# A change to a kernel

A Trainium2 kernel in raw Bass. Each change is traced through the code before it is run; then its result is given, and at the end why.

## The inputs

From the reference program:

~~~python
kernel_name = 'mk_flamingo_gated_d4_seqx_r8_870fe3'
~~~

The reference program's inputs, by name, type and shape:

~~~text
x: float32 [64, 128, 128]
ctx_1024: float32 [64, 120, 128]
mask_1x1xSxS2_ik1: int32 [1, 1, 128, 120]
g_xattn: float32 [4]
g_ffn: float32 [4]
L0_xattn_Wq: float32 [8, 8]
L0_xattn_Wk: float32 [8, 8]
L0_xattn_Wv: float32 [8, 8]
L0_xattn_Wo: float32 [128, 128]
L0_xattn_bo: float32 [128]
L0_ffn_rW1: float32 [64, 128]
L0_ffn_rb1: float32 [64]
L0_ffn_ln_g: float32 [64]
L0_ffn_ln_b: float32 [64]
L0_ffn_rW2: float32 [8, 64]
L0_ffn_rb2: float32 [8]
L0_ffn_qW: float32 [8, 128, 128]
L0_ffn_qb: float32 [8, 128]
L0_ffn_kW: float32 [8, 128, 128]
L0_ffn_kb: float32 [8, 128]
L0_ffn_vW: float32 [8, 128, 128]
L0_ffn_vb: float32 [8, 128]
L0_ffn_oW: float32 [8, 128, 128]
L0_ffn_ob: float32 [8, 128]
L1_xattn_W_out: float32 [128, 128]
L1_ffn_gate_w: float32 [128, 32]
L1_ffn_gate_b: float32 [32]
L1_ffn_w1: float32 [32, 128, 512]
L1_ffn_b1: float32 [32, 512]
L1_ffn_w2: float32 [32, 512, 128]
L1_ffn_b2: float32 [32, 128]
L2_xattn_Wq: float32 [128, 128]
L2_xattn_Wk: float32 [128, 128]
L2_xattn_Wv: float32 [128, 128]
L2_xattn_Wo: float32 [128, 128]
L2_ffn_gate_w: float32 [128, 8]
L2_ffn_w1: float32 [8, 128, 512]
L2_ffn_w2: float32 [8, 512, 128]
L3_xattn_w_sim: float32 [384]
L3_xattn_b_sim: float32 [1]
L3_xattn_W_qv: float32 [512, 128]
L3_xattn_b_qv: float32 [128]
L3_ffn_Win: float32 [128, 64]
L3_ffn_bin_: float32 [64]
L3_ffn_W1: float32 [64, 16]
L3_ffn_b1: float32 [64, 16]
L3_ffn_W2: float32 [64, 16]
L3_ffn_b2: float32 [64]
L3_ffn_Wout: float32 [64, 128]
L3_ffn_bout: float32 [128]
~~~

## The kernel

This version passes the check below. Parts that the changes do not touch are left out, as marked.

~~~python
from contextlib import ExitStack
import concourse.bass as bass
from concourse import mybir
F32 = mybir.dt.float32
F16 = mybir.dt.float16
BF16 = mybir.dt.bfloat16
U32 = mybir.dt.uint32
ALU = mybir.AluOpType
ACT = mybir.ActivationFunctionType
AX = mybir.AxisListType
P = 128
B = 64
S = 128
D = 128
NC = 120
T = B * S
HEADS = 16
HD = D // HEADS
# ... lines 19 to 23 left out
EPS = 1e-5
# ... lines 25 to 27 left out
TILE = 64
KROWS = TERMS * 2 * HD
MAXROW = KROWS
def strided(ap, offset, dims):
    return bass.AP(tensor=ap.tensor, offset=offset, ap=dims)
STAGES = ('x0', 'f0', 'x1', 'f1', 'x2', 'f2', 'x3', 'f3')
class Core:
    def __init__(self, nc, ctx):
        self.nc, self.ctx, self.names, self.numbers = nc, ctx, {}, set()
        sb = self.sb
        self.x = sb("x", [P, B, D])
        self.xnT = sb("xnT", [P, B * S])
        self.ctxT = sb("ctxT", [P, B * NC])
# ... lines 41 to 46 stand in the diff
        self.mlp_in = sb("mlp_in", [P, M3])
        self.mlp_w = sb("mlp_w", [P, 3 * I3 + 2 + D])
        self.mlp_bias = sb("mlp_bias", [P, D])
    def sb(self, name, shape, dt=F32, ctx=None):
        return (ctx or self.ctx).enter_context(self.nc.sbuf_tensor(self.unique(name), shape, dt))
    def ps(self, name, shape, ctx, dt=F32):
        return ctx.enter_context(self.nc.psum_tensor(self.unique(name), shape, dt))
# ... lines 54 to 56 left out
    def sem(self, name, ctx):
        s = ctx.enter_context(self.nc.semaphore(name))
        self.numbers.add(s.num)
        return s
# ... lines 61 to 63 left out
def load_inputs(nc, core, inp):
    x, ident = core.x, core.ident
    GB = 4
    steps = B // GB
    with ExitStack() as ctx:
# ... lines 69 to 75 stand in the diff
            @block.sync
            def _(sp):
                sp.dma_start(gates[:, 0:4], inp["g_xattn"].partition_broadcast(P)).then_inc(s_g, 16)
# ... lines 79 to 92 stand in the diff
                pool.wait_ge(s_zero, 1)
                pool.affine_select(out=ident[:, :], in_=ident[:, :], compare_op=ALU.not_equal, fill=1.0, base=0,
                                   pattern=[[-1, P]], channel_multiplier=1).then_inc(s_ident, 1)
                pool.wait_ge(s_ident, 1)
                pool.tensor_copy(core.ident_bf[:, :], ident[:, :]).then_inc(s_ident, 1)
                pool.wait_ge(s_ident, 2)
            @block.tensor
            def _(pe):
                pe.wait_ge(s_ident, 1)
                pe.sem_inc(s_out, 2)
# ... lines 103 to 111 left out
            def _(act):
                act.wait_ge(s_g, 32)
                act.activation(core.tanh_g[:, :], gates[:, :], ACT.Tanh).then_inc(s_g, 1)
                act.wait_ge(s_g, 33)
                with act.Fori(0, steps // 2) as it:
                    for par in range(2):
                        g = it * 2 + par
                        act.wait_ge(s_tr, g + 3)
                        act.activation(core.ctxT[:, bass.ds(g * (GB * NC), GB * NC)], pc[par][:, :],
                                       ACT.Copy).then_inc(s_out, 1)
                act.wait_ge(s_out, steps + 2)
def layernorm_transpose(nc, core, name, rows=None):
    x = core.x
    GB = 4
    steps = B // GB
# ... lines 127 to 133 stand in the diff
        KEEP = 2 if rows is None else PER
        xn = [core.sb(f"xn{i}", [P, GB, D], ctx=ctx) for i in range(KEEP)]
        pT = [core.ps(f"pT{i}", [P, GB * S], ctx) for i in range(2)]
        s_st, s_ar, s_std, s_rstd, s_xn_dve, s_xn_act, s_tr, s_out = (
            core.sem(f"{name}_{n}", ctx) for n in ("st", "ar", "std", "rstd", "xn_dve", "xn_act", "tr", "out"))
        s_row = [core.sem(f"{name}_row{i}", ctx) for i in range(KEEP)]
        with nc.Block() as block:
            @block.sync
            def _(sp):
                if rows is not None:
                    for s in s_row:
                        sp.sem_inc(s, 16)
# ... lines 146 to 220 left out
            def _(act):
# ... lines 222 to 225 left out
                def take(g, par):
                    act.wait_ge(s_tr, g + 3)
                    act.activation(core.xnT[:, bass.ds(g * (GB * S), GB * S)], pT[par][:, :],
                                   ACT.Copy).then_inc(s_out, 1)
                def apply(part):
                    act.wait_ge(s_rstd, part * 5 + 5)
                    for k in range(PER):
# ... lines 233 to 236 left out
                        for j in range(2, GB):
                            b = g * GB + j
                            ins = act.activation(xn[k % KEEP][:, j, :], x[:, b, :], ACT.Identity,
                                                 bias=shift[:, bass.ds(b, 1)], scale=core.rstd[:, bass.ds(b, 1)])
                        ins.then_inc(s_xn_act, 1)
                        if not isinstance(g, int) or g > 0:
                            take(g - 1, (k - 1) % 2)
                root(0)
                root(1)
                apply(0)
                with act.Fori(1, PARTS - 1) as part:
                    root(part + 1)
                    apply(part)
# ... lines 250 to 255 stand in the diff
        with nc.Block() as block:
            @block.sync
            def _(sp):
                ov = out.rearrange("b s d -> s b d")
                for g in range(4):
                    sp.dma_start(ov[:, 16 * g:16 * g + 16, :], core.x[:, 16 * g:16 * g + 16, :]).then_inc(s_st, 16)
                sp.wait_ge(s_st, 64)
def head_attention(nc, core, name, wq, wk, wv, wo, scale, mask=None, ctx_keys=True, experts=1, gate=None, coef=None,
# ... lines 264 to 266 left out
    U = B
# ... lines 268 to 271 left out
    N = experts * U
    softmax = not sigmoid
    staged = experts > 1
    krows = KROWS + 1 if softmax and mask is None else KROWS
    x, ident = core.x, core.ident
    with ExitStack() as ctx:
        def sb(n, shape, dt=F32):
            return core.sb(f"{name}_{n}", shape, dt, ctx)
        def sem(n):
            return core.sem(f"{name}_{n}", ctx)
# ... lines 282 to 318 left out
        s_const, s_zero, s_clear, s_ones, s_mask = (sem(n) for n in ("const", "zero", "clear", "ones", "mask"))
# ... lines 320 to 325 left out
            sem(n) for n in ("pv", "v", "score", "max", "mt", "neg", "negd", "st", "prob"))
        s_av, s_o, s_rec, s_norm, s_out, s_upd, s_bias, s_scaled = (
# ... lines 328 to 334 stand in the diff
        FREE = (s_qke, s_qlo, s_klo, s_bounce[0], s_bounce[1], s_pv, s_v, s_max, s_mt, s_neg, s_negd, s_st, s_prob, s_av, s_o,
                s_rec, s_norm, s_out, s_upd)
        def cnt(s, n):
            return n + AHEAD[id(s)]
# ... lines 339 to 370 left out
        with nc.Block() as block:
# ... lines 372 to 717 left out
            def _(dve):
# ... lines 719 to 743 left out
                def invert(u, done, n, i):
                    dve.wait_ge(s_sums[n], done * 32 + 32)
                    dve.wait_ge(s_norm, cnt(s_norm, u - 1))
                    dve.reciprocal(recip[i][:, :], sums[n][:, i, :]).then_inc(s_rec, 1)
                def update(u, k):
                    dve.wait_ge(s_out, cnt(s_out, u + 1))
                    if mask is not None:
                        dve.wait_ge(s_bias, u + 17)
# ... lines 752 to 757 stand in the diff
                        maxima(u, 0, i)
                    if live[6] and softmax:
                        n = (s.j - 6) // 2 % 2
                        invert(u - 6, s.it * 2 + (s.j - 6) // 4, n, i)
                    if s.scores and softmax:
                        maxima(u, 1, i)
                    if live[8]:
# ... lines 765 to 770 stand in the diff
        slot(i, i % unroll, lambda d, i=i: 0 <= i - d < n)
    with eng.Fori(lead // unroll, n // unroll) as it:
        for j in range(unroll):
            slot(it * unroll + j, j, lambda d: True)
# ... lines 775 to 777 left out
    def __init__(self, core, name, ctx, ahead=0):
        self.sem, self.ahead = core.sem(name, ctx), ahead
    def after(self, steps):
        return steps + self.ahead
# ... lines 782 to 785 left out
def project_tokens(nc, core, name, srcT, w, M, dst, bias=None):
    GB = 4
    steps = B // GB
# ... lines 789 to 791 left out
        rows = [core.sb(f"rows{i}", [P, GB * S], ctx=ctx) for i in range(2)]
        ps_r = [core.ps(f"ps_r{i}", [P, GB * S], ctx) for i in range(2)]
        ps_t = [core.ps(f"ps_t{i}", [P, GB * P], ctx) for i in range(2)]
        s_w = core.sem(f"{name}_w", ctx)
        s_mm, s_rows, s_tr, s_out = (Signal(core, f"{name}_{n}", ctx, a) for n, a in
                                     (("mm", 0), ("rows", 2), ("tr", 2), ("out", 2)))
        with nc.Block() as block:
            @block.sync
            def _(sp):
                start_ahead(sp, (s_rows, s_tr, s_out))
                sp.dma_start(w_sb[:, :], w).then_inc(s_w, 16)
                if bias is not None:
                    sp.dma_start(b_sb[:, :], bias).then_inc(s_w, 16)
                sp.wait_ge(s_w, 32 if bias is not None else 16)
# ... lines 806 to 834 left out
            def _(dve):
                def slot(i, j, live):
                    dve.wait_ge(s_tr.sem, s_tr.after(i + 1))
                    dve.tensor_copy(dst[:, bass.ds(i * GB, GB), :],
                                    ps_t[j][:, :].rearrange("p (b m) -> p b m", b=GB)[:, :, 0:M]).then_inc(s_out.sem, 1)
                skewed(dve, steps, 0, 2, slot)
                dve.wait_ge(s_out.sem, s_out.after(steps))
def transpose_tokens(nc, core, name, src, dstT):
    GB = 4
    steps = B // GB
# ... lines 845 to 847 left out
        s_in, s_tr, s_out = (Signal(core, f"{name}_{n}", ctx, a) for n, a in (("in", 0), ("tr", 2), ("out", 2)))
        with nc.Block() as block:
            @block.sync
            def _(sp):
                start_ahead(sp, (s_tr, s_out))
            @block.vector
            def _(dve):
                def slot(i, j, live):
                    dve.wait_ge(s_tr.sem, s_tr.after(i - 1))
                    dve.tensor_copy(tile[j][:, :, :], src[:, bass.ds(i * GB, GB), :]).then_inc(s_in.sem, 1)
                skewed(dve, steps, 0, 2, slot)
            @block.tensor
            def _(pe):
                def slot(i, j, live):
                    pe.wait_ge(s_in.sem, i + 1)
                    pe.wait_ge(s_out.sem, s_out.after(i - 1))
                    for b in range(GB):
                        mm = pe.transpose(ps_t[j][:, b * S:(b + 1) * S], tile[j][:, b, :], core.ident[:, :])
                    mm.then_inc(s_tr.sem, 1)
                skewed(pe, steps, 0, 2, slot)
            @block.scalar
            def _(act):
                def slot(i, j, live):
                    act.wait_ge(s_tr.sem, s_tr.after(i + 1))
                    act.activation(dstT[:, bass.ds(i * (GB * S), GB * S)], ps_t[j][:, :], ACT.Copy).then_inc(s_out.sem, 1)
                skewed(act, steps, 0, 2, slot)
                act.wait_ge(s_out.sem, s_out.after(steps))
def top_two(nc, core, name, logits, E, oh, w, rank=None):
# ... lines 876 to 880 left out
        tmp = core.sb("tmp", [P, B, E], ctx=ctx)
        ex = core.sb("ex", [P, B], ctx=ctx)
        s_desc, s_step, s_exp = (core.sem(f"{name}_{n}", ctx) for n in ("desc", "step", "exp"))
# ... lines 884 to 887 left out
            def _(pool):
                pool.iota(desc_i[:, :], [[-1, E]], base=E, channel_multiplier=0).then_inc(s_desc, 1)
                pool.wait_ge(s_desc, 1)
                pool.tensor_copy(desc[:, :], desc_i[:, :]).then_inc(s_desc, 1)
                pool.wait_ge(s_desc, 2)
# ... lines 893 to 895 left out
                def step(ins):
                    done[0] += 1
                    ins.then_inc(s_step, 1)
                    dve.wait_ge(s_step, done[0])
# ... lines 900 to 916 left out
            def _(act):
                act.wait_ge(s_step, 12)
                act.activation(ex[:, :], top[1][:, :], ACT.Exp).then_inc(s_exp, 1)
# ... lines 920 to 960 left out
                def _(pe):
                    pe.wait_ge(s_rows, 16 * (4 * SETS + SETS * E0 + 1))
                    for i in range(2):
                        pe.matmul(ps_row[i][:, :], one[:, :], bias_rows[:, i * 4:i * 4 + 4, :].rearrange("a e n -> a (e n)"),
                                  start=True, stop=False, skip_group_check=True)
                    for e in range(E0):
                        mm = pe.matmul(ps_row[e // 4][:, e % 4 * D:(e % 4 + 1) * D], value_bias[:, e:e + 1], out_rows[:, e, :],
                                       start=False, stop=True, skip_group_check=True)
                    mm.then_inc(s_fold, 1)
# ... lines 970 to 988 left out
                def _(pool):
                    pool.memset(mhalf[:, :], -0.5).then_inc(s_pow, 1)
                    pool.memset(one[:, :], 1.0).then_inc(s_clear, 1)
                    pool.memset(bias_steps[:, :, :], 0.0).then_inc(s_clear, 1)
                    pool.wait_ge(s_pow, 1)
                    pool.wait_ge(s_step, 7)
                    pool.tensor_tensor(rstd[:, :], tmp[0][:, :], mhalf[:, :], ALU.pow).then_inc(s_pow, 1)
                    pool.wait_ge(s_mlp, 240)
                    pool.tensor_copy(core.mlp_in[:, :], w_in_rep[:, :].rearrange("d (m i) -> d m i", i=I3)[:, :, 0])
# ... lines 998 to 1000 left out
                    def step(ins):
                        done[0] += 1
                        ins.then_inc(s_step, 1)
                        dve.wait_ge(s_step, done[0])
# ... lines 1005 to 1041 left out
        s_step = core.sem(f"{name}_step", ctx)
# ... lines 1043 to 1055 left out
def add_expert_bias(nc, core, name, by_token, bias_steps, s_diag):
    x = core.x
    TILES = B * E0 // P
    PER = P // E0
# ... lines 1060 to 1063 left out
        s_turned, s_gate, s_bias, s_add = (core.sem(f"{name}_{n}", ctx) for n in ("turned", "gate", "bias", "add"))
# ... lines 1065 to 1080 left out
            def _(act):
                act.wait_ge(s_turned, 1)
                act.activation(gate_t[:, :, :].rearrange("p m q -> p (m q)"), ps_t[:, :], ACT.Copy).then_inc(s_gate, 1)
            @block.vector
            def _(dve):
                for m in range(TILES):
                    for n in range(4):
                        dve.wait_ge(s_bias, m * 4 + n + 1)
                        xb = x[:, PER * m + 4 * n:PER * m + 4 * n + 4, :].rearrange("p b d -> p (b d)")
                        dve.tensor_tensor(xb, ps_b[n][:, :], xb, ALU.add).then_inc(s_add, 1)
                dve.wait_ge(s_add, 4 * TILES)
def context_attention(nc, core, name, w_out, scale, coef, mix=None):
    GB = 4
    steps = B // GB
    with ExitStack() as ctx:
# ... lines 1096 to 1103 left out
        by = [core.sb(f"{name}_by{i}", [P, GB], ctx=ctx) for i in range(4)]
        if mix is None:
            w_o = core.sb(f"{name}_w_o", [P, D], ctx=ctx)
        else:
# ... lines 1108 to 1112 left out
            bias = core.sb(f"{name}_bias", [P, D], ctx=ctx)
        ps_s, ps_t, ps_a, ps_o = ([core.ps(f"{name}_{n}{i}", [P, 512], ctx) for i in range(2)]
                                  for n in ("ps_s", "ps_t", "ps_a", "ps_o"))
        s_w, s_small, s_zero = (core.sem(f"{name}_{n}", ctx) for n in ("w", "small", "zero"))
        s_val = [core.sem(f"{name}_val{i}", ctx) for i in range(4)]
        s_query, s_score, s_max, s_exp, s_rec, s_pn, s_tr, s_pt, s_av, s_at, s_out, s_upd = (
# ... lines 1119 to 1124 stand in the diff
            def _(sp):
                start_ahead(sp, (s_query, s_score, s_max, s_exp, s_rec, s_pn, s_tr, s_pt, s_av, s_at, s_out, s_upd,
                                 s_xs, s_wf, s_xa))
                if mix is None:
                    sp.dma_start(w_o[:, :], w_out).then_inc(s_w, 16)
                else:
                    sp.dma_start(w_sim[:, :], mix[0]).then_inc(s_w, 16)
                    sp.dma_start(w4[:, :, :], mix[1]).then_inc(s_w, 16)
                    sp.dma_start(bias[:, :], mix[3].partition_broadcast(P)).then_inc(s_w, 16)
# ... lines 1134 to 1139 left out
                sp.wait_ge(s_w, wdma)
            @block.gpsimd
            def _(pool):
                for i in range(2):
                    pool.memset(probs[i][:, :, :], 0.0).then_inc(s_zero, 1)
                pool.wait_ge(s_zero, 2)
                def slot(i, j, live):
                    if live(2):
# ... lines 1148 to 1156 stand in the diff
                act.wait_ge(s_w, wdma)
                act.wait_ge(s_zero, 2)
                def slot(i, j, live):
                    p = j % 2
                    if live(0):
                        act.wait_ge(s_score.sem, s_score.after(i - 1))
                        src = core.xnT[:, bass.ds(i * (GB * S), GB * S)]
                        if mix is None:
                            ins = act.activation(query[p][:, :], src, ACT.Copy)
                        else:
                            ins = act.activation(query[p][:, :], src, ACT.Identity, bias=w_sim[:, 1:2],
                                                 scale=w_sim[:, 0:1])
# ... lines 1169 to 1235 left out
            def _(dve):
                dve.wait_ge(s_w, wdma)
                def slot(i, j, live):
# ... lines 1239 to 1247 left out
                    if live(1):
# ... lines 1249 to 1251 left out
                        if mix is None:
                            dve.wait_ge(s_upd.sem, s_upd.after(i - 4))
# ... lines 1254 to 1259 left out
                    if live(2) and mix is None:
                        dve.wait_ge(s_av.sem, s_av.after(i - 1))
                        dve.wait_ge(s_out.sem, s_out.after(i - 3))
                        dve.tensor_copy(attT[p][:, :], ps_a[p][:, :]).then_inc(s_at.sem, 1)
                    if live(3):
# ... lines 1265 to 1276 stand in the diff
                            ins = dve.scalar_tensor_tensor(w_first[p][:, b, :], w4[:, 3, :],
                                                           mix[2][:, bass.ds(i * GB + (b - 2 * GB), 1)], w4[:, 0, :],
                                                           ALU.mult, ALU.add)
                        ins.then_inc(s_wf.sem, 1)
                        dve.wait_ge(s_at.sem, s_at.after(i - 1))
                        dve.tensor_tensor(xa[p][:, :], attT[p][:, :],
                                          core.xnT[:, bass.ds(i * (GB * S) - 2 * GB * S, GB * S)], ALU.mult
                                          ).then_inc(s_xa.sem, 1)
# ... lines 1285 to 1295 stand in the diff
    with ExitStack() as ctx:
        own = core.sb("own", [P, B, 1], ctx=ctx)
        best = core.sb("best", [P, P], ctx=ctx)
        wide = nc.dram_tensor(f"{name}_wide", (B, S), F32, kind="Internal").ap()
        project_tokens(nc, core, f"{name}p", core.xnT, w1, 1, own, b_sim)
        with ExitStack() as ictx:
# ... lines 1302 to 1307 left out
            s_w, s_zero, s_tr, s_step, s_store = (core.sem(f"{name}_{n}", ictx) for n in
# ... lines 1309 to 1312 left out
                def _(sp):
                    start_ahead(sp, (s_query, s_score, s_best))
                    sp.dma_start(w[:, :], w_sim).then_inc(s_w, 16)
                    sp.wait_ge(s_w, 16)
                    sp.wait_ge(s_step, 5)
                    sp.dma_start(wide, spreadw[0:B, :]).then_inc(s_store, 16)
                    sp.wait_ge(s_store, 16)
                @block.gpsimd
                def _(pool):
                    pool.memset(best[:, :], 0.0).then_inc(s_zero, 1)
                    pool.wait_ge(s_zero, 1)
# ... lines 1324 to 1372 left out
                def _(sp):
                    start_ahead(sp, (s_prod, s_hc))
                    def slot(i, j, live):
                        sp.wait_ge(s_prod.sem, s_prod.after(i - 1))
                        src = wide[bass.ds(i * GB, GB), :].rearrange("b s -> (b s)").partition_broadcast(P)
                        sp.dma_start(rows[j][:, :], src).then_inc(s_in[j], 16)
                    skewed(sp, steps, 0, 2, slot)
                @block.gpsimd
                def _(pool):
                    def slot(i, j, live):
                        pool.wait_ge(s_in[j], i * 8 + 16 - 8 * j)
                        pool.wait_ge(s_hc.sem, s_hc.after(i - 1))
                        pool.tensor_tensor(prod[j][:, :], rows[j][:, :], core.xnT[:, bass.ds(i * (GB * S), GB * S)],
                                           ALU.mult).then_inc(s_prod.sem, 1)
                    skewed(pool, steps, 0, 2, slot)
                @block.vector
                def _(dve):
                    def slot(i, j, live):
                        dve.wait_ge(s_prod.sem, s_prod.after(i + 1))
                        dve.tensor_reduce(hc[:, bass.ds(i * GB, GB)],
                                          prod[j][:, :].rearrange("p (b s) -> p b s", b=GB), AX.X,
                                          ALU.add).then_inc(s_hc.sem, 1)
                    skewed(dve, steps, 0, 2, slot)
                    dve.wait_ge(s_hc.sem, s_hc.after(steps))
# ... lines 1397 to 1415 left out
def feature_mlps(nc, core, name, inp, coef, out):
    CHUNK, HALF = 1024, 64
    N = B * S // 2 // CHUNK
    PER = CHUNK // S
# ... lines 1420 to 1425 left out
        shift = core.sb("shift", [P, I3], ctx=ctx)
# ... lines 1427 to 1433 left out
        s_diag, s_prep, s_bias, s_s, s_hid, s_byd, s_byp, s_gsb, s_out, s_upd, s_st = (
            core.sem(f"{name}_{n}", ctx) for n in
            ("diag", "prep", "bias", "s", "hid", "byd", "byp", "gsb", "out", "upd", "st"))
# ... lines 1437 to 1559 left out
def dispatch_tables(nc, core, inp, name, E, gate_w, gate_b, tanh_g, high, low, fetch, weight, cap=None, expert=None):
    with ExitStack() as ctx:
# ... lines 1562 to 1571 left out
        before = core.sb("before", [P, P], ctx=ctx)
# ... lines 1573 to 1583 left out
        N, BANKS = B * E, B * E // 512
        ps_b = [core.ps(f"ps_b{i}", [P, 512], ctx) for i in range(BANKS)]
        ps_n = [core.ps(f"ps_n{i}", [P, 512], ctx) for i in range(BANKS)]
        s_c, s_step, s_mm = (core.sem(f"{name}t_{n}", ctx) for n in ("c", "step", "mm"))
# ... lines 1588 to 1591 left out
            def _(sp):
                sp.dma_start(before[:, :], inp["before"]).then_inc(s_c, 16)
                sp.wait_ge(s_c, READY)
            @block.gpsimd
            def _(pool):
                pool.memset(ones[:, :], 1.0).then_inc(s_c, 1)
                if expert is not None:
                    pool.iota(number_i[:, :], [[1, blocks]], base=0, channel_multiplier=0).then_inc(s_number, 1)
                    pool.wait_ge(s_number, 1)
                    pool.tensor_copy(number[:, :], number_i[:, :]).then_inc(s_number, 1)
                    pool.wait_ge(s_number, 2)
            @block.tensor
            def _(pe):
                pe.wait_ge(s_c, READY)
                pe.wait_ge(s_step, 1)
                for i in range(BANKS):
                    cols = slice(i * 512, (i + 1) * 512)
                    pe.matmul(ps_b[i][:, :], before[:, :], chosen[:, cols], start=True, stop=True).then_inc(s_mm, 1)
                    pe.matmul(ps_n[i][:, :], ones[:, :], chosen[:, cols], start=True, stop=True).then_inc(s_mm, 1)
# ... lines 1611 to 1613 left out
                def step(ins):
                    done[0] += 1
                    ins.then_inc(s_step, 1)
                    dve.wait_ge(s_step, done[0])
# ... lines 1618 to 1680 left out
    KEEP = 8
    N = 2 * B
# ... lines 1683 to 1689 left out
        ps = core.ps("ps_place", [P, 512], ctx)
        s_num, s_low, s_even, s_odd, s_mm, s_step = (
            core.sem(f"{name}_{n}", ctx) for n in ("num", "low", "even", "odd", "mm", "step"))
# ... lines 1693 to 1735 left out
def expert_mlps(nc, core, name, inp, x_rows, token, ye):
    CH, FC, HALF = ROWS1 // P, F1 // P, ROWS1 // 2
    with ExitStack() as ctx:
        rows = [[core.sb(f"rows{i}{c}", [P, D], ctx=ctx) for c in range(CH)] for i in range(2)]
        idx = [[core.sb(f"idx{i}{c}", [P, 1], U32, ctx=ctx) for c in range(CH)] for i in range(2)]
# ... lines 1741 to 1750 left out
        s_w = [core.sem(f"{name}_w{i}", ctx) for i in range(4)]
        s_in = core.swdge[0:2]
        s_idx, s_go = (core.sem(f"{name}_{n}", ctx) for n in ("idx", "go"))
        s_st = [core.sem(f"{name}_st{i}", ctx) for i in range(2)]
        s_tr, s_xT, s_h, s_gelu, s_y, s_out = (Signal(core, f"{name}_{n}", ctx, a) for n, a in (
            ("tr", 2), ("xT", 2), ("h", 8), ("gelu", 8), ("y", 4), ("out", 3)))
# ... lines 1757 to 1866 left out
def sparse_experts(nc, core, name, x_rows, token, expert, w1, w2, s_w, ye):
    GB, CH = 4, F2 // P
    steps = expert.shape[1] // GB
    with ExitStack() as ctx:
        rows = [[core.sb(f"rows{i}{c}", [P, D], ctx=ctx) for c in range(GB)] for i in range(2)]
        idx = [[core.sb(f"idx{i}{c}", [P, 1], U32, ctx=ctx) for c in range(GB)] for i in range(2)]
# ... lines 1873 to 1880 left out
        s_idx, s_go, s_w1 = (core.sem(f"{name}_{n}", ctx) for n in ("idx", "go", "w1"))
        s_st = [core.sem(f"{name}_st{i}", ctx) for i in range(2)]
        s_tr, s_xT, s_h, s_rel, s_y, s_out = (Signal(core, f"{name}_{n}", ctx, a) for n, a in (
            ("tr", 2), ("xT", 2), ("h", 8), ("rel", 8), ("y", 4), ("out", 3)))
        with nc.Block() as block:
# ... lines 1886 to 1943 left out
            def _(act):
                def slot(i, j, live):
                    p = j % 2
                    if live(1):
                        act.wait_ge(s_h.sem, s_h.after(i))
                        act.wait_ge(s_y.sem, s_y.after(i - 2))
                        for f in range(CH):
                            act.activation(hid[1 - p][:, f, :], ps_h[f][:, :], ACT.Relu).then_inc(s_rel.sem, 1)
                skewed(act, steps, 1, 2, slot)
            @block.vector
            def _(dve):
# ... lines 1955 to 1961 left out
                def slot(i, j, live):
                    p = j % 2
                    if live(0):
                        dve.wait_ge(s_h.sem, s_h.after(i - 1))
                        for c in range(GB):
                            e = dve.value_load(expert[0:1, bass.ds(i * GB + c, 1)], min_val=0, max_val=E2 - 1)
                            ins = dve.tensor_copy(w1_of[p][c][:, :], w1[:, bass.ds(e, 1), :].rearrange("p a f -> p (a f)"))
# ... lines 1969 to 1978 left out
def gather_outputs(nc, core, name, ye, fetch, weight, s_got):
    GB = 4
    steps = B // GB
    with ExitStack() as ctx:
# ... lines 1983 to 1989 stand in the diff
            def _(sp):
                start_ahead(sp, (s_upd,))
            @block.gpsimd
            def _(pool):
                def slot(i, j, live):
                    pool.wait_ge(s_idx, i + 1)
                    pool.wait_ge(s_upd.sem, s_upd.after(i - 1))
                    pool.sem_inc(s_go, 1)
# ... lines 1998 to 2004 left out
            def _(dve):
                def slot(i, j, live):
                    if live(0):
# ... lines 2008 to 2011 left out
                        for b in range(GB):
                            for k in range(2):
                                ins = dve.tensor_copy(idx[j][b][k][:, :], fetch[:, bass.ds(i * GB + b, 1), k])
                        ins.then_inc(s_idx, 1)
                    if live(1):
                        dve.wait_ge(s_got[1 - j], (i - 1 - (1 - j)) * (GB * 16) + GB * 2 * 16)
                        for k in range(2):
                            if k == 1:
                                dve.wait_ge(s_first, i)
                            for b in range(GB):
                                bb = i * GB + (b - GB)
                                xb = core.x[:, bass.ds(bb, 1), :]
# ... lines 2024 to 2031 stand in the diff
    with ExitStack() as ctx:
        token = core.sb("token", [P, blocks + 2 * ROWS1 // P], U32, ctx)
        fetch = core.sb("fetch", [P, B, 2], U32, ctx)
        weight = [core.sb(f"weight{i}", [P, B], ctx=ctx) for i in range(2)]
        with ExitStack() as fctx:
# ... lines 2037 to 2042 left out
def sparse_feed_forward(nc, core, inp, x_rows):
    blocks = 2 * T // P + E2
    ye = nc.dram_tensor("f2_ye", (blocks * P, D), F32, kind="Internal").ap()
    with ExitStack() as ctx:
# ... lines 2047 to 2050 left out
        with ExitStack() as wctx:
# ... lines 2052 to 2054 left out
            with nc.Block() as block:
                @block.sync
                def _(sp):
                    sp.dma_start(w1[:, :, :], inp["f2_w1"]).then_inc(s_w, 16)
                    sp.dma_start(w2[:, :, :, :], inp["f2_w2"]).then_inc(s_w, 16)
# ... lines 2060 to 2064 left out
            sparse_experts(nc, core, "f2", x_rows, token, expert, w1, w2, s_w, ye)
        gather_outputs(nc, core, "g2", ye, fetch, weight, core.swdge[6:8])
def program(nc, inp, out, stages):
    with ExitStack() as ctx:
        core = Core(nc, ctx)
        core.inp = inp
# ... lines 2071 to 2082 stand in the diff
                table_o = nc.dram_tensor("f0_table_o", (E0 + 1, P, D), F32, kind="Internal").ap()
                layer0_gates(nc, core, inp, gate, table_w, table_o)
                head_attention(nc, core, "f0", table_w, None, None, table_o, scale=float(HD) ** -0.5, ctx_keys=False,
                               experts=E0, gate=gate)
        core.recycle_semaphores()
        if "x1" in stages:
            layernorm_transpose(nc, core, "ln2")
            context_attention(nc, core, "x1", inp["x1_wo"], float(HD) ** -0.5, g[:, 1:2])
        if "f1" in stages:
            x_rows = nc.dram_tensor("f1_rows", (T, D), F32, kind="Internal").ap()
            layernorm_transpose(nc, core, "ln3", x_rows)
# ... lines 2094 to 2116 stand in the diff
def block_diagonal_heads(np, w):
    z = np.zeros((1, D, D), w.dtype)
# ... lines 2119 to 2225 left out
~~~

## The check

Each version is built for the chip and then run in the instruction-level simulator with its race detector on. The run must end, and the outputs must be finite and agree with the reference within bounds. A version can fail by a data race, a semaphore race, a deadlock, NaN or inf, wrong values, a read of memory that it has not written, or a refusal by the build. The simulator fills memory that was never written with NaN and refuses most reads of bytes that still belong to an earlier tile. The race detector takes semaphore waits and drains, with what follows from them, as order. Queue order serves between TensorE's matmuls and transposes, except in the row-tile case below; on another engine it does not order a compute instruction's write after an earlier compute instruction's read, whatever the distance. It also counts as data races, when nothing orders them, two engines on one PSUM bank and 32-partition quadrant, reads included; two matmuls from different row tiles of one tiling mode into one bank and quadrant; and two Pool instructions in which different Q7 cores both read or both write the same 16 partitions, the cores being counted from each operand's start partition. A wait on an engine's compute instruction covers its earlier compute instructions. Most reads of SBUF or PSUM bytes last written under another tensor's name are refused, padding included.

## Change 1, to the kernel above

~~~diff
--- before.py
+++ after.py
@@ -41,6 +41,7 @@
         self.ident = sb("ident", [P, P])
         self.ident_bf = sb("ident_bf", [P, P], BF16)
         self.tanh_g = sb("tanh_g", [P, 8])
+        self.stats = sb("stats", [P, B, 6])
         self.mean = sb("mean", [P, B])
         self.rstd = sb("rstd", [P, B])
         self.swdge = [self.sem(f"swdge{i}", ctx) for i in range(8)]
@@ -69,7 +70,8 @@
         cbuf = [core.sb(f"cbuf{i}", [NC, GB, D], ctx=ctx) for i in range(2)]
         gates = core.sb("gates", [P, 8], ctx=ctx)
         pc = [core.ps(f"pc{i}", [P, GB * NC], ctx) for i in range(2)]
-        s_x, s_g, s_zero, s_ident = (core.sem(n, ctx) for n in ("li_x", "li_g", "li_zero", "li_ident"))
+        s_g, s_zero, s_ident, s_moments = (core.sem(n, ctx) for n in ("li_g", "li_zero", "li_ident", "li_moments"))
+        s_x = [core.sem(f"li_x{i}", ctx) for i in range(2)]
         s_ctx = [core.sem(f"li_ctx{i}", ctx) for i in range(2)]
         s_tr, s_out = (core.sem(n, ctx) for n in ("li_tr", "li_out"))
         with nc.Block() as block:
@@ -79,14 +81,26 @@
                 sp.dma_start(gates[:, 4:8], inp["g_ffn"].partition_broadcast(P)).then_inc(s_g, 16)
                 xv = inp["x"].rearrange("b s d -> s b d")
                 sp.sem_inc(s_tr, 2)
+                sp.sem_inc(s_moments, 2 * GB)
                 with sp.Fori(0, steps // 2) as it:
                     for par in range(2):
                         g = it * 2 + par
                         sp.wait_ge(s_tr, g + 1)
+                        sp.wait_ge(s_moments, g * GB + GB)
                         sp.dma_start(cbuf[par][:, :, :], inp["ctx_1024"][bass.ds(g * GB, GB), :, :]
                                      .rearrange("b s d -> s b d")).then_inc(s_ctx[par], 16)
-                        sp.dma_start(x[:, bass.ds(g * GB, GB), :], xv[:, bass.ds(g * GB, GB), :]).then_inc(s_x, 16)
-                sp.wait_ge(s_x, 16 * steps)
+                        sp.dma_start(x[:, bass.ds(g * GB, GB), :], xv[:, bass.ds(g * GB, GB), :]).then_inc(s_x[par], 16)
+                for par in range(2):
+                    sp.wait_ge(s_x[par], 8 * steps)
+            @block.vector
+            def _(dve):
+                with dve.Fori(0, steps // 2) as it:
+                    for par in range(2):
+                        g = it * 2 + par
+                        dve.wait_ge(s_x[par], it * 16 + 16)
+                        for j in range(GB):
+                            dve.bn_stats(core.stats[:, g * GB + j, :], x[:, g * GB + j, :]).then_inc(s_moments, 1)
+                dve.wait_ge(s_moments, B + 2 * GB)
             @block.gpsimd
             def _(pool):
                 pool.memset(ident[:, :], 0.0).then_inc(s_zero, 1)
@@ -127,7 +141,7 @@
     PARTS = 4
     N, PER = B // PARTS, steps // PARTS
     with ExitStack() as ctx:
-        stats = core.sb("stats", [P, B, 6], ctx=ctx)
+        stats = core.stats
         tmp = [core.sb(f"ln_tmp{i}", [P, B], ctx=ctx) for i in range(3)]
         std = core.sb("ln_std", [P, B], ctx=ctx)
         shift = core.sb("ln_shift", [P, B], ctx=ctx)
@@ -250,6 +264,115 @@
                 apply(PARTS - 1)
                 take(steps - 1, (steps - 1) % 2)
                 act.wait_ge(s_out, steps + 2)
+def normalise_transpose(nc, core, name, rows=None):
+    x, stats, mean, rstd = core.x, core.stats, core.mean, core.rstd
+    GB, KEEP, OWN = 4, 4, 3
+    steps = B // GB
+    turns = steps // KEEP
+    with ExitStack() as ctx:
+        tmp = [core.sb(f"nt_tmp{i}", [P, B], ctx=ctx) for i in range(3)]
+        std = core.sb("nt_std", [P, B], ctx=ctx)
+        shift = core.sb("nt_shift", [P, B], ctx=ctx)
+        xn = [core.sb(f"xn{i}", [P, GB, D], ctx=ctx) for i in range(KEEP)]
+        pT = [core.ps(f"pT{i}", [P, GB * S], ctx) for i in range(2)]
+        s_step, s_var, s_std, s_shift, s_xn_dve, s_xn_act, s_tr, s_out = (
+            core.sem(f"{name}_{n}", ctx) for n in ("step", "var", "std", "shift", "xn_dve", "xn_act", "tr", "out"))
+        s_row = [core.sem(f"{name}_row{i}", ctx) for i in range(KEEP)]
+        with nc.Block() as block:
+            @block.sync
+            def _(sp):
+                if rows is not None:
+                    for s in s_row:
+                        sp.sem_inc(s, 16)
+                    with sp.Fori(0, turns) as turn:
+                        for k in range(KEEP):
+                            g = turn * KEEP + k
+                            sp.wait_ge(s_xn_dve, g + 1)
+                            sp.wait_ge(s_xn_act, g + 1)
+                            sp.dma_start(rows[bass.ds(g * (GB * S), GB * S), :].rearrange("(b s) d -> s b d", b=GB),
+                                         xn[k][:, :, :]).then_inc(s_row[k], 16)
+                    for s in s_row:
+                        sp.wait_ge(s, 16 * turns + 16)
+            @block.vector
+            def _(dve):
+                done = [0]
+                def step(ins):
+                    done[0] += 1
+                    ins.then_inc(s_step, 1)
+                def finished():
+                    dve.wait_ge(s_step, done[0])
+                dve.sem_inc(s_tr, KEEP)
+                me, mo, t = stats[:, :, 1], stats[:, :, 4], [v[:, :] for v in tmp]
+                step(dve.tensor_tensor(t[1], me, mo, ALU.subtract))
+                step(dve.tensor_tensor(t[2], stats[:, :, 2], stats[:, :, 5], ALU.add))
+                step(dve.tensor_tensor(t[0], me, mo, ALU.add))
+                finished()
+                step(dve.scalar_tensor_tensor(t[1], t[1], 0.25, t[1], ALU.mult, ALU.mult))
+                step(dve.tensor_scalar(t[2], t[2], 1.0 / D, EPS, ALU.mult, ALU.add))
+                finished()
+                dve.tensor_tensor(t[1], t[1], t[2], ALU.add).then_inc(s_var, 1)
+                step(dve.tensor_scalar(mean[:, :], t[0], 0.5, None, ALU.mult))
+                dve.wait_ge(s_std, 1)
+                step(dve.reciprocal(rstd[:, :], std[:, :]))
+                finished()
+                step(dve.scalar_tensor_tensor(t[2], rstd[:, :], -0.5, rstd[:, :], ALU.mult, ALU.mult))
+                finished()
+                dve.wait_ge(s_var, 1)
+                step(dve.tensor_tensor(t[2], t[2], t[1], ALU.mult))
+                finished()
+                step(dve.scalar_tensor_tensor(rstd[:, :], t[2], 1.5, rstd[:, :], ALU.add, ALU.mult))
+                finished()
+                dve.scalar_tensor_tensor(shift[:, :], mean[:, :], -1.0, rstd[:, :], ALU.mult, ALU.mult).then_inc(s_shift, 1)
+                with dve.Fori(0, turns) as turn:
+                    for k in range(KEEP):
+                        g = turn * KEEP + k
+                        dve.wait_ge(s_tr, g + 1)
+                        if rows is not None:
+                            dve.wait_ge(s_row[k], turn * 16 + 16)
+                        for j in range(OWN):
+                            b = g * GB + j
+                            ins = dve.tensor_scalar(xn[k][:, j, :], x[:, b, :], mean[:, bass.ds(b, 1)],
+                                                    rstd[:, bass.ds(b, 1)], ALU.subtract, ALU.mult)
+                        ins.then_inc(s_xn_dve, 1)
+            @block.tensor
+            def _(pe):
+                pe.sem_inc(s_out, 2)
+                with pe.Fori(0, turns) as turn:
+                    for k in range(KEEP):
+                        g = turn * KEEP + k
+                        pe.wait_ge(s_xn_dve, g + 1)
+                        pe.wait_ge(s_xn_act, g + 1)
+                        pe.wait_ge(s_out, g + 1)
+                        for j in range(GB):
+                            mm = pe.transpose(pT[k % 2][:, j * S:(j + 1) * S], xn[k][:, j, :], core.ident[:, :])
+                        mm.then_inc(s_tr, 1)
+            @block.scalar
+            def _(act):
+                def apply(g, k, turn):
+                    act.wait_ge(s_tr, g + 1)
+                    if rows is not None:
+                        act.wait_ge(s_row[k], turn * 16 + 16)
+                    for j in range(OWN, GB):
+                        b = g * GB + j
+                        ins = act.activation(xn[k][:, j, :], x[:, b, :], ACT.Identity, bias=shift[:, bass.ds(b, 1)],
+                                             scale=rstd[:, bass.ds(b, 1)])
+                    ins.then_inc(s_xn_act, 1)
+                def take(g, k):
+                    act.wait_ge(s_tr, g + KEEP + 1)
+                    act.activation(core.xnT[:, bass.ds(g * (GB * S), GB * S)], pT[k % 2][:, :], ACT.Copy).then_inc(s_out, 1)
+                act.wait_ge(s_var, 1)
+                act.activation(std[:, :], tmp[1][:, :], ACT.Sqrt).then_inc(s_std, 1)
+                act.wait_ge(s_shift, 1)
+                for k in range(KEEP):
+                    apply(k, k, 0)
+                    if k > 0:
+                        take(k - 1, k - 1)
+                with act.Fori(1, turns) as turn:
+                    for k in range(KEEP):
+                        apply(turn * KEEP + k, k, turn)
+                        take(turn * KEEP + k - 1, (k - 1) % 2)
+                take(steps - 1, 1)
+                act.wait_ge(s_out, steps + 2)
 def store_output(nc, core, out):
     with ExitStack() as ctx:
         s_st = core.sem("so_store", ctx)
@@ -328,7 +451,7 @@
             sem(n) for n in ("av", "o", "rec", "norm", "out", "upd", "bias", "scaled"))
         s_sums = [sem(f"sums{i}") for i in range(2)]
         s_vals = [sem(f"vals{i}") for i in range(2)]
-        s_turn, s_blank = sem("turn"), sem("blank")
+        s_moments, s_turn, s_blank = sem("moments"), sem("turn"), sem("blank")
         AHEAD = {id(s_qke): 2, id(s_qlo): 1, id(s_klo): 1, id(s_bounce[0]): 1, id(s_bounce[1]): 1, id(s_pv): 4, id(s_v): 6, id(s_max): 2,
                  id(s_mt): 2, id(s_neg): 1, id(s_negd): 1, id(s_st): 32, id(s_prob): 9, id(s_av): 8,
                  id(s_o): 4, id(s_rec): 3, id(s_norm): 4, id(s_out): 4, id(s_upd): 8}
@@ -752,6 +875,9 @@
                     xb = x[:, k, :]
                     by = gate[:, bass.ds(u, 1)] if gate is not None else coef
                     dve.scalar_tensor_tensor(xb, ps_out, by, xb, ALU.mult, ALU.add).then_inc(s_upd, 1)
+                    if not staged:
+                        dve.wait_ge(s_upd, cnt(s_upd, u + 1))
+                        dve.bn_stats(core.stats[:, k, :], xb).then_inc(s_moments, 1)
                 def slot(s):
                     u, i, live = s.u, s.odd, s.live
                     if s.scores and softmax:
@@ -765,6 +891,8 @@
                         update(u - 8, s.k)
                 steps(dve, slot)
                 dve.wait_ge(s_upd, cnt(s_upd, N))
+                if not staged:
+                    dve.wait_ge(s_moments, N)
 def skewed(eng, n, depth, unroll, slot):
     lead = -(-depth // unroll) * unroll
     for i in range(lead):
@@ -1119,6 +1247,7 @@
             Signal(core, f"{name}_{n}", ctx, 4) for n in
             ("query", "score", "max", "exp", "rec", "pn", "tr", "pt", "av", "at", "out", "upd"))
         s_xs, s_wf, s_xa = (Signal(core, f"{name}_{n}", ctx, 4) for n in ("xs", "wf", "xa"))
+        s_scaled, s_bias, s_moments = (core.sem(f"{name}_{n}", ctx) for n in ("scaled", "bias", "moments"))
         wdma = 16 * (1 if mix is None else 3)
         with nc.Block() as block:
             @block.sync
@@ -1148,9 +1277,16 @@
                         pool.wait_ge(s_out.sem, s_out.after(i - 3))
                         pool.tensor_tensor(xs[j % 2][:, :], core.xnT[:, bass.ds(i * (GB * S) - 2 * GB * S, GB * S)],
                                            probs_zero(), ALU.add).then_inc(s_xs.sem, 1)
+                    if live(0):
+                        xb = core.x[:, bass.ds(i * GB, GB), :] if not isinstance(i, int) else core.x[:, i * GB:i * GB + GB, :]
+                        pool.tensor_tensor(xb, xb, bias[:, :].unsqueeze(1).to_broadcast([P, GB, D]), ALU.add
+                                           ).then_inc(s_bias, 1)
                 def probs_zero():
                     return strided(probs[0][:, :, :], NC, [[GB * P, P], [0, GB * S // 8], [1, 8]])
                 if mix is not None:
+                    pool.wait_ge(s_w, wdma)
+                    pool.tensor_scalar(bias[:, :], bias[:, :], coef, None, ALU.mult).then_inc(s_scaled, 1)
+                    pool.wait_ge(s_scaled, 1)
                     skewed(pool, steps, 2, 4, slot)
             @block.scalar
             def _(act):
@@ -1265,12 +1401,19 @@
                         dve.wait_ge(s_out.sem, s_out.after(i - 2))
                         if mix is None:
                             dve.wait_ge(s_pn.sem, s_pn.after(i - 2))
+                        else:
+                            dve.wait_ge(s_bias, i - 2)
                         for b in range(GB):
                             xb = core.x[:, bass.ds(i * GB + (b - 3 * GB), 1), :]
                             ins = dve.scalar_tensor_tensor(xb, ps_o[1 - p][:, b * D:(b + 1) * D].unsqueeze(1),
                                                            by[(j - 3) % 4][:, b:b + 1] if mix is None else coef, xb,
                                                            ALU.mult, ALU.add)
                         ins.then_inc(s_upd.sem, 1)
+                        if mix is not None:
+                            dve.wait_ge(s_upd.sem, s_upd.after(i - 2))
+                            for b in range(GB):
+                                bb = i * GB + (b - 3 * GB)
+                                dve.bn_stats(core.stats[:, bb, :], core.x[:, bb, :]).then_inc(s_moments, 1)
                     if live(2) and mix is not None:
                         dve.wait_ge(s_out.sem, s_out.after(i - 3))
                         for b in range(GB):
@@ -1285,11 +1428,7 @@
                 skewed(dve, steps, 3, 4, slot)
                 dve.wait_ge(s_upd.sem, s_upd.after(steps))
                 if mix is not None:
-                    dve.tensor_scalar(bias[:, :], bias[:, :], coef, None, ALU.mult).then_inc(s_upd.sem, 1)
-                    dve.wait_ge(s_upd.sem, s_upd.after(steps + 1))
-                    dve.tensor_tensor(core.x[:, :, :], core.x[:, :, :],
-                                      bias[:, :].unsqueeze(1).to_broadcast([P, B, D]), ALU.add).then_inc(s_upd.sem, 1)
-                    dve.wait_ge(s_upd.sem, s_upd.after(steps + 2))
+                    dve.wait_ge(s_moments, B)
 def best_token_context(nc, core, name, w_sim, w1, b_sim, hc):
     GB = 4
     steps = B // GB
@@ -1983,7 +2122,7 @@
         y = [[[core.sb(f"ga_y{i}{b}{k}", [P, D], ctx=ctx) for k in range(2)] for b in range(GB)] for i in range(2)]
         idx = [[[core.sb(f"ga_idx{i}{b}{k}", [P, 1], U32, ctx=ctx) for k in range(2)] for b in range(GB)]
                for i in range(2)]
-        s_idx, s_first, s_go = (core.sem(f"{name}_{n}", ctx) for n in ("idx", "first", "go"))
+        s_idx, s_first, s_go, s_moments = (core.sem(f"{name}_{n}", ctx) for n in ("idx", "first", "go", "moments"))
         s_upd = Signal(core, f"{name}_upd", ctx, 3)
         with nc.Block() as block:
             @block.sync
@@ -2024,8 +2163,12 @@
                                 ins = dve.scalar_tensor_tensor(xb, y[1 - j][b][k][:, :].unsqueeze(1),
                                                                weight[k][:, bass.ds(bb, 1)], xb, ALU.mult, ALU.add)
                             ins.then_inc(s_first if k == 0 else s_upd.sem, 1)
+                        dve.wait_ge(s_upd.sem, s_upd.after(i))
+                        for b in range(GB):
+                            bb = i * GB + (b - GB)
+                            dve.bn_stats(core.stats[:, bb, :], core.x[:, bb, :]).then_inc(s_moments, 1)
                 skewed(dve, steps, 1, 2, slot)
-                dve.wait_ge(s_upd.sem, s_upd.after(steps))
+                dve.wait_ge(s_moments, B)
 def routed_experts(nc, core, inp, x_rows):
     ye = nc.dram_tensor("f1_ye", (E1 * ROWS1, D), F32, kind="Internal").ap()
     blocks = E1 * ROWS1 // P
@@ -2071,12 +2214,12 @@
         load_inputs(nc, core, inp)
         g = core.tanh_g
         if "x0" in stages:
-            layernorm_transpose(nc, core, "ln0")
+            normalise_transpose(nc, core, "ln0")
             head_attention(nc, core, "x0", inp["x0_wq"], inp["x0_wk"], inp["x0_wv"], inp["x0_wo"],
                            scale=float(D) ** -0.5, mask=inp["mask"], coef=g[:, 0:1])
         core.recycle_semaphores()
         if "f0" in stages:
-            layernorm_transpose(nc, core, "ln1")
+            normalise_transpose(nc, core, "ln1")
             with ExitStack() as fctx:
                 gate = core.sb("gate0", [P, B * E0], ctx=fctx)
                 table_w = nc.dram_tensor("f0_table_w", (E0 + 1, P, 3 * D + 2), F32, kind="Internal").ap()
@@ -2094,23 +2237,23 @@
             routed_experts(nc, core, inp, x_rows)
         core.recycle_semaphores()
         if "x2" in stages:
-            layernorm_transpose(nc, core, "ln4")
+            normalise_transpose(nc, core, "ln4")
             head_attention(nc, core, "x2", inp["x2_wq"], inp["x2_wk"], inp["x2_wv"], inp["x2_wo"],
                            scale=float(HD) ** -0.5, coef=g[:, 2:3], sigmoid=True)
         if "f2" in stages:
             x_rows = nc.dram_tensor("f2_rows", (T, D), F32, kind="Internal").ap()
-            layernorm_transpose(nc, core, "ln5", x_rows)
+            normalise_transpose(nc, core, "ln5", x_rows)
             sparse_feed_forward(nc, core, inp, x_rows)
         core.recycle_semaphores()
         if "x3" in stages:
-            layernorm_transpose(nc, core, "ln6")
+            normalise_transpose(nc, core, "ln6")
             with ExitStack() as fctx:
                 hc = core.sb("hc", [P, B], ctx=fctx)
                 best_token_context(nc, core, "x3b", inp["x3_w_sim"], inp["x3_w1"], inp["x3_b_sim"], hc)
                 context_attention(nc, core, "x3", None, 1.0, g[:, 3:4],
                                   mix=(inp["x3_w_sim"], inp["x3_w4"], hc, inp["x3_b"]))
         if "f3" in stages:
-            layernorm_transpose(nc, core, "ln7")
+            normalise_transpose(nc, core, "ln7")
             feature_mlps(nc, core, "f3", inp, g[:, 7:8], out)
         else:
             store_output(nc, core, out)
~~~

### Trace

1. Hunks in order.
- Core: persistent `stats` [P, 64, 6] fp32.
- load_inputs: `s_x` split in two, new `s_moments`, new vector block writing `core.stats`.
- layernorm_transpose: local `stats` becomes `core.stats`.
- New `normalise_transpose`: tmp x3, std, shift, `xn` x4, `pT` x2, twelve semaphores.
- head_attention: `s_moments`, a wait plus `bn_stats` after each update when not staged, a final wait.
- context_attention: `s_scaled`, `s_bias`, `s_moments`; Pool scales the bias and adds it to x; DVE waits, takes statistics; the old tail add is removed.
- gather_outputs: `s_moments`, wait plus `bn_stats`; the last wait changes.
- program: six calls switch function for ln0, ln1, ln4, ln5, ln6, ln7.

2. Space. `stats` adds 64*6*4 = 1536 bytes per partition outside the layernorms. `xn` is 4 * 2048 = 8192 bytes, where the old form kept 4096 without rows and 8192 with rows (PER = 4). The totals of the attention and MLP scopes sit on left-out lines, so no sum can be formed. PSUM in the new function is two tiles of 4*128*4 = 2048 bytes, one bank each.

3. load_inputs. `sp.sem_inc(s_moments, 2 * GB)` gives 8. SP waits `g * GB + GB`: g=0 needs 4, g=1 needs 8, both met. g=2 needs 12, that is 8 + 4, the statistics of group 0. g=15 needs 64 = 8 + 56, groups 0 to 13. DVE waits `s_x[par] >= it*16+16`. Could two DMAs share `s_x[0]` in flight, so that the wait fills from both? The DMA of g=2 is issued only after group 0's four `bn_stats`, which themselves followed the full 16 of group 0. One transfer per semaphore is in flight, as the Trainium skill's DMA page asks. SP's end wait is 8*16 = 128 = 8 transfers * 16. DVE's end wait is 72 = 64 + 8. SP's advance of 8 precedes any x DMA in SP's order, so no DVE increment precedes it. No cycle: groups 0 and 1 need nothing from DVE, and `s_tr` comes from PE, which does not touch x in the printed lines.

4. Who fills `core.stats` before each reader? ln0: load_inputs, with x loaded and unchanged. ln1: x0's head_attention, experts=1, so `not staged`. ln2 follows f0 (staged, no statistics), but still calls `layernorm_transpose`. ln3 follows x1 with `mix` None, also no statistics, and still the old function. ln4: f1's gather_outputs; its call inside routed_experts is left out, and the printed name `fetch` and the weights point to it. ln5: x2, experts=1. ln6: f2's gather, last in sparse_feed_forward. ln7: x3 with `mix`. The switched set is exactly the set with fresh statistics.

5. Statistics arithmetic in the new function. The mean is (me+mo)*0.5. t1 = 0.25*(me-mo)^2, t2 = (sum of fields 2 and 5)/128 + EPS, and their sum is variance plus eps for two halves of 64. Newton: t2 = -0.5 r^2, times v, then (t2+1.5)*r, which is right. shift = -mean*rstd. DVE gives (x-mean)*rstd and ACT gives x*rstd+shift, the same value.

6. Its DVE hazards. Steps 1 to 3 write t1, t2, t0, and `finished()` waits 3. Steps 4 and 5 are in place on t1 and t2, and the wait is 5. The `s_var` add reads t1, t2 and writes t1. Step 6 reads t0, ready. Step 7 reads std after `s_std` 1, wait 7. Step 8 overwrites t2, which the `s_var` add had read: is that write ordered? The wait for 7 covers earlier DVE instructions, and the add is among them. Step 9 reads t1 after `s_var` 1 and t2 after wait 8. Step 10 updates rstd after 9; shift reads rstd after 10, and mean (step 6) is covered. ACT reads `tmp[1]` after `s_var`; t1 is not written again. ACT reads shift and rstd after `s_shift`, whose instruction covers the rest.

7. Its loop. `s_tr` starts at 4 from DVE, `s_out` at 2 from PE. g=0..3: DVE and ACT waits 1..4 are met. g=4 needs 5, the transposes of g=0, so `xn[0]` is free on both writers. g=15 needs 16 = 4 + 12, transposes 0..11; the slot's previous user is g=11. PE at g=2 waits `s_out` 3, the take of group 0 from `pT[0]`. `take(g)` waits g+5, the transposes of g. In the Fori, k=0 takes group turn*4-1, odd, with (k-1)%2 = 1: the right bank. Bank conflict? PE rewrites `pT[0]` for g=2 only after take(0) completes, and ACT reads it only after all four transposes of g=0, since PE matmuls complete in order.
Deadlock? ACT order is apply(3), take(2), apply(4), take(3). apply(4) needs transpose 0, already done. PE at g=3 needs `s_out` 4, take(1), issued before. At the end, take(15) and `s_out` >= 18 = 16+2. It drains.

8. With rows (ln5). `s_row[k]` starts at 16; turn 0 waits 16, turn 1 waits 32, the store of turn 0. SP issues the store of turn 1 only after both writers passed 32, so one DMA is in flight per semaphore. The end wait is 16*4+16 = 80. SP waits both `s_xn_dve` and `s_xn_act` at g+1. DVE owns rows j=0..2, ACT j=3: disjoint.

9. head_attention. `update(u, k)` increments `s_upd` once; the new wait is `cnt(s_upd, u + 1)` = u+9. For u=0 that is 9 = 8 ahead + this update; for u=63 it is 72, equal to the existing end wait. The DVE read-after-write on xb is therefore ordered, which the Trainium skill's Vector page says the drain alone does not give. `s_moments` reaches 64 = N. Each k has its own six fields. Could the new self-wait close a cycle? It waits only on a DVE instruction already issued. The writer behind `s_bias, u+17` is left out; the update waits for it first.

10. context_attention with mix, Pool. `s_w` >= 48 covers the bias DMA; the in-place scale by coef (`tanh_g`, SBUF [P,1]) is followed by `s_scaled` 1. The bias is then only read, and the old DVE use is gone. skewed(16, 2, 4): lead 4, so i=0..3 are Python ints, i=4..15 registers, then the tail with `live(0)` false. Bias adds total 16. DVE at slot i updates group i-3 and waits `s_bias >= i-2`: i=3 needs 1 (group 0), i=18 needs 16 (group 15). So does DVE's write follow Pool's read and write of the same group? Yes, exactly. Other groups are disjoint bytes. All operands start at partition 0, so each Q7 core keeps its own partitions.

11. Pool cycle check. Pool at slot i waits `s_out.after(i-3)`, that is group i-4 finished, before adding bias for group i. DVE at slot i needs bias i-3, given at Pool slot i-3, which itself needed `s_out` only up to group i-7. No cycle. GpSimd touches no PSUM here. The result x + coef*bias + coef*ps is the old sum in another order, a rounding difference.

12. DVE statistics there. `s_upd.after(i - 2)` = i+2; the update of group i-3 is increment i-2 above 4. It is on the last of four instructions and covers the others. bb = 4i + b - 12: 0..3 at i=3, 60..63 at i=18. `s_moments` is 64 = B at the end, so the removed tail waits are replaced. For x1 these paths are skipped.

13. gather_outputs. At slot i, group i-1 gets its k=1 update, increment i of `s_upd`, which starts at 3: after(i) = i+3 is that update. The statistics read x after both k passes. i=1 reads 0..3, i=16 reads 60..63. The final wait is 64, and the last `bn_stats` already follows the `s_upd` wait for group 15.

14. Forecast. Every count closes on its real value. The riskiest new access is Pool's in-place add on x beside DVE's update of x, closed by `dve.wait_ge(s_bias, i - 2)`. The remaining doubt is space and the semaphore supply, which the left-out lines keep from being summed. A pass is expected.

Verdict before the run: it passes the check (chance of passing: 84 in 100).

### Result

The version passed the check. It also gave the right result on a Trainium2 chip.

## Why change 1 passed

A near version failed with a semaphore race:

~~~text
SemaphoreRace: SP (I-82) increments semaphore 112:li_x0 from 16 to 32 and is not ordered after DVE (I-25265)'s wait for it >= 16, which can be met by SP (I-82) (incremented it to 16) and also by this update: on hardware the wait may pass after either.
~~~

From that version to this one:

~~~diff
--- before.py
+++ after.py
@@ -82,8 +82,10 @@
                 xv = inp["x"].rearrange("b s d -> s b d")
                 sp.sem_inc(s_tr, 2)
+                sp.sem_inc(s_moments, 2 * GB)
                 with sp.Fori(0, steps // 2) as it:
                     for par in range(2):
                         g = it * 2 + par
                         sp.wait_ge(s_tr, g + 1)
+                        sp.wait_ge(s_moments, g * GB + GB)
                         sp.dma_start(cbuf[par][:, :, :], inp["ctx_1024"][bass.ds(g * GB, GB), :, :]
                                      .rearrange("b s d -> s b d")).then_inc(s_ctx[par], 16)
@@ -99,5 +101,5 @@
                         for j in range(GB):
                             dve.bn_stats(core.stats[:, g * GB + j, :], x[:, g * GB + j, :]).then_inc(s_moments, 1)
-                dve.wait_ge(s_moments, B)
+                dve.wait_ge(s_moments, B + 2 * GB)
             @block.gpsimd
             def _(pool):
@@ -1276,10 +1278,10 @@
                         pool.tensor_tensor(xs[j % 2][:, :], core.xnT[:, bass.ds(i * (GB * S) - 2 * GB * S, GB * S)],
                                            probs_zero(), ALU.add).then_inc(s_xs.sem, 1)
-                def probs_zero():
-                    return strided(probs[0][:, :, :], NC, [[GB * P, P], [0, GB * S // 8], [1, 8]])
                     if live(0):
                         xb = core.x[:, bass.ds(i * GB, GB), :] if not isinstance(i, int) else core.x[:, i * GB:i * GB + GB, :]
                         pool.tensor_tensor(xb, xb, bias[:, :].unsqueeze(1).to_broadcast([P, GB, D]), ALU.add
                                            ).then_inc(s_bias, 1)
+                def probs_zero():
+                    return strided(probs[0][:, :, :], NC, [[GB * P, P], [0, GB * S // 8], [1, 8]])
                 if mix is not None:
                     pool.wait_ge(s_w, wdma)
~~~

The tightest place is the x load in `load_inputs`. Groups of one parity share `s_x[par]`, and DVE waits `it * 16 + 16` before its `bn_stats`.

In the near version, SP's issue of group 2 waited only for `sp.wait_ge(s_tr, g + 1)`. That is 3: the advance of 2 plus PE's increment for group 0. PE works on the context rows and says nothing about x or DVE's wait. SP could therefore raise `li_x0` from 16 to 32 while DVE's wait for 16 was still open, exactly as the message says.

The passing version adds `sp.wait_ge(s_moments, g * GB + GB)`. For group 2 it needs 12 = 8 ahead + 4 `bn_stats` of group 0, and those follow the wait for 16. For group 15 it needs 64 = 8 + 56, so groups 0 to 13 are done. Groups 0 and 1 need 4 and 8, which the advance supplies, so the loop starts. DVE's last wait becomes 72 = 64 + 8.

The deciding rule is behind the message: an increment that a wait for a DMA's increment did not count must be ordered after that wait or after the increments that it counted, and here it was ordered after neither. The Trainium skill's DMA page gives the hardware ground: with two DMAs in flight on one semaphore, the later one's early engine completions can fill the count of the earlier.

The trace in hindsight. The forecast was right. Step 3 decided it: it asked whether two DMAs could share `s_x[0]` in flight and closed that with `s_moments`, the very line the near version lacked. Step 14 ranked Pool's in-place add on x as riskiest; that access is held by `dve.wait_ge(s_bias, i - 2)`, but the near run broke in the load. The near version's other difference is at that access: its `if live(0)` bias add stood after the `return` of `probs_zero`, so it never ran and nothing there incremented `s_bias` for DVE's wait. That is a separate fault, which the message does not report and which this version also repairs. Step 4's source for ln4 rested on a left-out call, and the tail slots in steps 10, 12 and 13 on left-out lines of `skewed`. The pass settles the space and semaphore-supply doubts of steps 2 and 14.

To carry over. When a new engine starts to wait on per-parity DMA semaphores inside a load loop, check that the issue of the next DMA on the same semaphore waits for something that this consumer does after its own wait, or for the full count of the previous DMA on that semaphore, itself or through an engine that waited for that count, and not only for the progress of another consumer that did not wait for it.
